# Macaron block: half-weighted token-shift FFN, linear attention, FFN, with layer norms

A Trainium2 kernel in raw Bass, and a series of changes to it. Each change is traced through the code, then its result is given.

The kernel runs 24 units: eight batch rows through a first FFN (units 0 to 7), through linear attention (8 to 15) and through a second FFN (16 to 23), with `X` resident in SBUF. Each compute engine has its own instruction stream that walks `STEPS` from -4 to 24 and, at step s, works on several units in different stages, from `stats_of(s + 4)` down to work on unit s - 1 or s - 2. PE does matmuls and transposes into eight PSUM banks that the FFN and attention phases share; ACT and DVE evacuate those banks, and Pool computes the normalization's scale and shift and the FFN residual sums. Most SBUF stages are rings of two to four buffers indexed by the unit. Semaphores count finished units per stage, through `layers(u)` for the FFNs and `atts(u)` for attention, and in the step loop most cross-engine hand-overs and bank reuses wait on such a count or are ordered behind one.

## The reference

~~~python
import numpy as np
import jax
import jax.numpy as jnp
def _softmax(x, axis=-1):
    return jax.nn.softmax(x, axis=axis)
def _gelu(x):
    return jax.nn.gelu(x, approximate=True)
def _silu(x):
    return jax.nn.silu(x)
def _sigmoid(x):
    return jax.nn.sigmoid(x)
def _layernorm(x, axis=-1, eps=1e-05):
    m = jnp.mean(x, axis=axis, keepdims=True)
    v = jnp.var(x, axis=axis, keepdims=True)
    return (x - m) / jnp.sqrt(v + eps)
def _scatter_add(tgt, idx, src, axis=0):
    return tgt.at[idx].add(src)
def _segment_sum(src, seg, n):
    return jax.ops.segment_sum(src, seg, n)
kernel_name = 'mk_macaron_d1_jaxref_r8_a0e4fb'
def setup_inputs(seed: int=0):
    np.random.seed(seed)
    _w = jnp.asarray
    def _L0_attn_setup():
        import jax, jax.numpy as jnp
        import numpy as np
        HEADS = 16
        def _fm(t):
            return jax.nn.elu(t) + 1.0
        key = jax.random.key(seed)
        ks = jax.random.split(key, 9)
        B, N, D = (4, 1024, 128)
        s = 1.0 / np.sqrt(D)
        return {'x': jax.random.normal(ks[0], (B, N, D), dtype=jnp.float32), 'wq': jax.random.normal(ks[1], (D, D), dtype=jnp.float32) * s, 'bq': jnp.zeros((D,), dtype=jnp.float32), 'wk': jax.random.normal(ks[2], (D, D), dtype=jnp.float32) * s, 'bk': jnp.zeros((D,), dtype=jnp.float32), 'wv': jax.random.normal(ks[3], (D, D), dtype=jnp.float32) * s, 'bv': jnp.zeros((D,), dtype=jnp.float32), 'wo': jax.random.normal(ks[4], (D, D), dtype=jnp.float32) * s, 'bo': jnp.zeros((D,), dtype=jnp.float32)}
    _L0_attn_in = _L0_attn_setup()
    def _L0_ffn_setup():
        import jax, jax.numpy as jnp
        import numpy as np
        DIM = 128
        def _reference_tuple_inner(x, W_r, W_k, W_v, mu_r, mu_k):
            B, T, C = x.shape
            x_prev = jnp.concatenate([jnp.zeros((B, 1, C), x.dtype), x[:, :-1, :]], axis=1)
            xr = mu_r * x + (1.0 - mu_r) * x_prev
            xk = mu_k * x + (1.0 - mu_k) * x_prev
            r = jax.nn.sigmoid(jnp.einsum('btc,dc->btd', xr, W_r))
            k = jnp.einsum('btc,dc->btd', xk, W_k)
            k_act = jnp.square(jax.nn.relu(k))
            out = r * jnp.einsum('btc,dc->btd', k_act, W_v)
            new_state = x[:, -1, :]
            return (out, new_state)
        key = jax.random.key(seed)
        ks = jax.random.split(key, 6)
        B, T, C = (8, 256, DIM)
        x = jax.random.normal(ks[0], (B, T, C), dtype=jnp.float32)
        s = 1.0 / np.sqrt(C)
        W_r = jax.random.uniform(ks[1], (C, C), jnp.float32, -s, s)
        W_k = jax.random.uniform(ks[2], (C, C), jnp.float32, -s, s)
        W_v = jax.random.uniform(ks[3], (C, C), jnp.float32, -s, s)
        mu_r = jax.random.uniform(ks[4], (C,), jnp.float32)
        mu_k = jax.random.uniform(ks[5], (C,), jnp.float32)
        return {'x': x, 'W_r': W_r, 'W_k': W_k, 'W_v': W_v, 'mu_r': mu_r, 'mu_k': mu_k}
    _L0_ffn_in = _L0_ffn_setup()
    _d = {'L0_attn_x': _L0_attn_in['x'], 'L0_attn_wq': _L0_attn_in['wq'], 'L0_attn_bq': _L0_attn_in['bq'], 'L0_attn_wk': _L0_attn_in['wk'], 'L0_attn_bk': _L0_attn_in['bk'], 'L0_attn_wv': _L0_attn_in['wv'], 'L0_attn_bv': _L0_attn_in['bv'], 'L0_attn_wo': _L0_attn_in['wo'], 'L0_attn_bo': _L0_attn_in['bo'], 'L0_ffn_W_r': _L0_ffn_in['W_r'], 'L0_ffn_W_k': _L0_ffn_in['W_k'], 'L0_ffn_W_v': _L0_ffn_in['W_v'], 'L0_ffn_mu_r': _L0_ffn_in['mu_r'], 'L0_ffn_mu_k': _L0_ffn_in['mu_k']}
    _x0 = _d['L0_attn_x']
    _d['L0_attn_x'] = jax.random.normal(jax.random.fold_in(jax.random.key(seed), 1), (8, 512, 128), dtype=_x0.dtype)
    del _x0
    return _d
def reference(L0_attn_x, L0_attn_wq, L0_attn_bq, L0_attn_wk, L0_attn_bk, L0_attn_wv, L0_attn_bv, L0_attn_wo, L0_attn_bo, L0_ffn_W_r, L0_ffn_W_k, L0_ffn_W_v, L0_ffn_mu_r, L0_ffn_mu_k):
    def _L0_attn_ref(x, wq, bq, wk, bk, wv, bv, wo, bo):
        import jax, jax.numpy as jnp
        import numpy as np
        HEADS = 16
        def _fm(t):
            return jax.nn.elu(t) + 1.0
        B, N, D = x.shape
        H = HEADS
        Dh = D // H
        q = _fm((x @ wq + bq).reshape(B, N, H, Dh))
        k = _fm((x @ wk + bk).reshape(B, N, H, Dh))
        v = (x @ wv + bv).reshape(B, N, H, Dh)
        kv = jnp.einsum('bnhd,bnhe->bhde', k, v)
        z = 1.0 / (jnp.einsum('bnhd,bhd->bnh', q, k.sum(axis=1)) + 1e-06)
        scores = jnp.einsum('bnhd,bhde,bnh->bnhe', q, kv, z)
        out = scores.reshape(B, N, D) @ wo + bo
        return out
    def _L0_ffn_ref(x, W_r, W_k, W_v, mu_r, mu_k):
        import jax, jax.numpy as jnp
        import numpy as np
        DIM = 128
        def _reference_tuple_inner(x, W_r, W_k, W_v, mu_r, mu_k):
            B, T, C = x.shape
            x_prev = jnp.concatenate([jnp.zeros((B, 1, C), x.dtype), x[:, :-1, :]], axis=1)
            xr = mu_r * x + (1.0 - mu_r) * x_prev
            xk = mu_k * x + (1.0 - mu_k) * x_prev
            r = jax.nn.sigmoid(jnp.einsum('btc,dc->btd', xr, W_r))
            k = jnp.einsum('btc,dc->btd', xk, W_k)
            k_act = jnp.square(jax.nn.relu(k))
            out = r * jnp.einsum('btc,dc->btd', k_act, W_v)
            new_state = x[:, -1, :]
            return (out, new_state)
        return _reference_tuple_inner(x, W_r, W_k, W_v, mu_r, mu_k)[0]
    x = L0_attn_x
    x = x + 0.5 * _L0_ffn_ref(_layernorm(x, axis=-1), L0_ffn_W_r, L0_ffn_W_k, L0_ffn_W_v, L0_ffn_mu_r, L0_ffn_mu_k)
    x = x + _L0_attn_ref(_layernorm(x, axis=-1), L0_attn_wq, L0_attn_bq, L0_attn_wk, L0_attn_bk, L0_attn_wv, L0_attn_bv, L0_attn_wo, L0_attn_bo)
    x = x + 0.5 * _L0_ffn_ref(_layernorm(x, axis=-1), L0_ffn_W_r, L0_ffn_W_k, L0_ffn_W_v, L0_ffn_mu_r, L0_ffn_mu_k)
    return x
_drawn_inputs = setup_inputs
def setup_inputs(seed=0):
    import zlib
    import numpy as np
    out = dict(_drawn_inputs(seed))
    spreads = {'L0_attn_bq': (0.0, 0.8),
     'L0_attn_bk': (0.0, 0.8),
     'L0_attn_bv': (0.0, 0.1),
     'L0_attn_bo': (0.0, 0.1)}
    factors = {'L0_attn_wq': 3.95, 'L0_ffn_W_r': 3.196, 'L0_ffn_mu_r': 6.319}
    for name, (base, spread) in spreads.items():
        noise = np.random.default_rng([zlib.crc32(name.encode()), seed]).standard_normal(out[name].shape)
        drawn = base * np.exp(spread * noise) if base else spread * noise
        out[name] = jnp.asarray(drawn.astype(out[name].dtype))
    for name, factor in factors.items():
        out[name] = (out[name] * factor).astype(out[name].dtype)
    return out
~~~

## The kernel

This version passes the check below.

~~~python
import numpy as np
import concourse.bass as bass
from concourse import mybir
from contextlib import ExitStack
W_R, W_K, W_V, WQ, WK, WV, WO = range(7)
MU_R, MU_K, BQ, BV = range(4)
BK, BO = range(2)
HEADS = 16
LN_EPS = 1e-5
DEN_EPS = 1e-6
def macaron_block(nc: bass.Bass, x: bass.AP, weights: bass.AP, columns: bass.AP, rows: bass.AP, out: bass.AP):
    fp32 = mybir.dt.float32
    bf16 = mybir.dt.bfloat16
    ALU = mybir.AluOpType
    ACT = mybir.ActivationFunctionType
    B, S, D = x.shape
    P = 128
    T = S // P
    DH = D // HEADS
    assert D == P and S == 512
    UNITS = 3 * B
    MV = nc.vector.BN_AGGR_DIM
    def ffn(u):
        return 0 <= u < B or 2 * B <= u < UNITS
    def att(u):
        return B <= u < 2 * B
    def layers(u):
        return u + 1 if u < B else B if u < 2 * B else u + 1 - B
    def atts(u):
        return min(max(u + 1 - B, 0), B)
    def act_tiles(u):
        return range(1, T) if att(u) else range(2, T)
    ctx = ExitStack()
    with ctx:
        def sb(name, shape, dt=fp32):
            return ctx.enter_context(nc.sbuf_tensor(name, shape, dt))
        def sem(name):
            return ctx.enter_context(nc.semaphore(name))
        X = sb("X", [P, B, T, D])
        W = sb("W", [P, 7, D])
        Wv4 = sb("Wv4", [P, D])
        COL = sb("COL", [P, 4])
        ROW = sb("ROW", [P, 2, D])
        prev_mu = sb("prev_mu", [P, 2])
        bv_heads = sb("bv_heads", [P, D])
        bv_wo = sb("bv_wo", [P, D])
        ident = sb("ident", [P, P])
        head_mask = sb("head_mask", [P, HEADS, DH])
        head_of = sb("head_of", [P, HEADS])
        ones = sb("ones", [P, 1])
        minus_half = sb("minus_half", [P, T])
        third = sb("third", [P, P], bf16)
        bias_k = sb("bias_k", [P, T, D], bf16)
        part = [sb(f"part{n}", [P, D], bf16 if n < 2 else fp32) for n in range(4)]
        def ring(name, n, shape):
            return [sb(f"{name}{i}", shape) for i in range(n)]
        stats = ring("stats", 4, [P, T, nc.vector.BN_STATS_DIM])
        mean_var = ring("mean_var", 4, [P, T, MV])
        var_eps = ring("var_eps", 4, [P, T])
        rstd = ring("rstd", 4, [P, T])
        neg_mean = ring("neg_mean", 4, [P, T])
        shift = ring("shift", 4, [P, T])
        xn = ring("xn", 4, [P, T, D])
        xnT = ring("xnT", 3, [P, S])
        xkT = ring("xkT", 2, [P, S])
        xrT = ring("xrT", 2, [P, S])
        kpos = ring("kpos", 2, [P, S])
        kact = ring("kact", 2, [P, S])
        gate = ring("gate", 2, [P, T, D])
        gated = ring("gated", 2, [P, T, D])
        ek = ring("ek", 2, [P, T, D])
        rk = ring("rk", 2, [P, T, D])
        kf = ring("kf", 2, [P, T, D])
        eq = ring("eq", 2, [P, S])
        rq = ring("rq", 2, [P, S])
        qfT = ring("qfT", 2, [P, S])
        gram = ring("gram", 2, [P, D])
        kf2 = ring("kf2", 2, [P, T // 2, D])
        kf1 = ring("kf1", 2, [P, D])
        ksum = ring("ksum", 2, [P, 1])
        ksum_head = ring("ksum_head", 2, [P, HEADS])
        kvT = ring("kvT", 2, [P, D])
        kvo = ring("kvo", 2, [P, D])
        den = ring("den", 2, [P, T, HEADS])
        z = ring("z", 2, [P, T, HEADS])
        z_wide = ring("z_wide", 2, [P, T, HEADS, DH])
        qzT = ring("qzT", 2, [P, S])
        bank = [ctx.enter_context(nc.psum_tensor(f"bank{i}", [P, 512], fp32)) for i in range(8)]
        bank_T = bank[0:2]
        bank_K, bank_R, bank_V = bank[2:4], bank[4:6], bank[6:8]
        bank_k, bank_q, bank_d = bank[2], bank[4], bank[6]
        bank_g, bank_z, bank_o = bank[3], bank[5], bank[7]
        x_loaded = [sem(f"x_loaded{c}") for c in range(B)]
        consts_loaded = sem("consts_loaded")
        id_made = sem("id_made")
        masks_made = sem("masks_made")
        pool_step = sem("pool_step")
        bias_ready = sem("bias_ready")
        bias_step = sem("bias_step")
        setup_done = sem("setup_done")
        stats_done = sem("stats_done")
        mean_var_ready = sem("mean_var_ready")
        var_eps_done = sem("var_eps_done")
        rstd_ready = sem("rstd_ready")
        xn_ready = sem("xn_ready")
        t_ready = sem("t_ready")
        xnT_ready = sem("xnT_ready")
        mu_x_ready = sem("mu_x_ready")
        shift_ready = sem("shift_ready")
        xn_act_ready = sem("xn_act_ready")
        bo_added = sem("bo_added")
        kf2_done = sem("kf2_done")
        kf1_ready = sem("kf1_ready")
        bv_wo_ps_ready = sem("bv_wo_ps_ready")
        bv_wo_ready = sem("bv_wo_ready")
        xk_ready = sem("xk_ready")
        xr_ready = sem("xr_ready")
        k_ready = sem("k_ready")
        r_ready = sem("r_ready")
        kpos_done = sem("kpos_done")
        kact_ready = sem("kact_ready")
        gate_ready = sem("gate_ready")
        v_ready = sem("v_ready")
        gated_ready = sem("gated_ready")
        x_gated = sem("x_gated")
        ak_ready = sem("ak_ready")
        aq_ready = sem("aq_ready")
        ek_ready = sem("ek_ready")
        eq_ready = sem("eq_ready")
        kf_ready = sem("kf_ready")
        qf_ready = sem("qf_ready")
        gram_ps_ready = sem("gram_ps_ready")
        ksum_ps_ready = sem("ksum_ps_ready")
        gram_ready = sem("gram_ready")
        ksum_ready = sem("ksum_ready")
        kvT_ps_ready = sem("kvT_ps_ready")
        kvT_ready = sem("kvT_ready")
        den_ps_ready = sem("den_ps_ready")
        den_done = sem("den_done")
        z_ready = sem("z_ready")
        z_wide_ready = sem("z_wide_ready")
        zT_ready = sem("zT_ready")
        kvo_ps_ready = sem("kvo_ps_ready")
        kvo_ready = sem("kvo_ready")
        qz_ready = sem("qz_ready")
        o_ready = sem("o_ready")
        x_attended = sem("x_attended")
        stored = sem("stored")
        N_CONST = 3
        STEPS = range(-4, UNITS + 1)
        block = ctx.enter_context(nc.Block())
        def tiles(ap):
            return ap.rearrange("(t p) d -> p t d", p=P)
        @block.sync
        def _(sp):
            for c in range(B):
                sp.dma_start(X[:, c], tiles(x[c])).then_inc(x_loaded[c], 16)
            for c in range(B):
                sp.wait_ge(x_gated, B + c + 1)
                sp.dma_start(tiles(out[c]), X[:, c]).then_inc(stored, 16)
            sp.wait_ge(stored, 16 * B)
        @block.gpsimd
        def _(pool):
            nc.gpsimd.memset(ident[:], 0.0).then_inc(pool_step, 1)
            nc.gpsimd.memset(minus_half[:], -0.5).then_inc(pool_step, 1)
            pool.wait_ge(pool_step, 2)
            nc.gpsimd.affine_select(out=ident[:], in_=ident[:], compare_op=ALU.not_equal, fill=1.0, base=0,
                                    pattern=[[-1, P]], channel_multiplier=1).then_inc(id_made, 1)
            def rstd_of(u):
                r = u % 4
                pool.wait_ge(mean_var_ready, u + 1)
                if u >= 4:
                    pool.wait_ge(xn_act_ready, u - 3)
                nc.gpsimd.tensor_scalar(var_eps[r][:], mean_var[r][:, :, 1], 1.0, LN_EPS, ALU.mult,
                                        ALU.add).then_inc(var_eps_done, 1)
                nc.gpsimd.tensor_scalar(neg_mean[r][:], mean_var[r][:, :, 0], -1.0, 0.0, ALU.mult, ALU.add)
                pool.wait_ge(var_eps_done, u + 1)
                nc.gpsimd.tensor_tensor(rstd[r][:], var_eps[r][:], minus_half[:], ALU.pow).then_inc(rstd_ready, 1)
                pool.wait_ge(rstd_ready, u + 1)
                nc.gpsimd.tensor_tensor(shift[r][:], neg_mean[r][:], rstd[r][:], ALU.mult).then_inc(shift_ready, 1)
            def add_bo(u):
                pool.wait_ge(xn_ready, u + 1)
                pool.wait_ge(xn_act_ready, u + 1)
                bo = ROW[:, BO, :].unsqueeze(1).to_broadcast([P, T, D])
                nc.gpsimd.tensor_tensor(X[:, u % B], X[:, u % B], bo, ALU.add).then_inc(bo_added, 1)
            def sum_kf(u):
                n = atts(u)
                k = kf[u % 2]
                pool.wait_ge(kf_ready, n)
                if n > 2:
                    pool.wait_ge(ksum_ps_ready, n - 2)
                nc.gpsimd.tensor_tensor(kf2[u % 2][:], k[:, 0:T // 2, :], k[:, T // 2:T, :], ALU.add).then_inc(kf2_done, 1)
                pool.wait_ge(kf2_done, n)
                nc.gpsimd.tensor_tensor(kf1[u % 2][:], kf2[u % 2][:, 0, :], kf2[u % 2][:, 1, :],
                                        ALU.add).then_inc(kf1_ready, 1)
            def add_gated(u):
                pool.wait_ge(gated_ready, layers(u))
                nc.gpsimd.tensor_tensor(X[:, u % B], X[:, u % B], gated[u % 2][:], ALU.add).then_inc(x_gated, 1)
            def masks():
                nc.gpsimd.memset(head_mask[:], 1.0).then_inc(pool_step, 1)
                nc.gpsimd.memset(head_of[:], 1.0).then_inc(pool_step, 1)
                pool.wait_ge(pool_step, 4)
                for lo in range(2):
                    base, sign = ((0, 1), (DH - 1, -1))[lo]
                    nc.gpsimd.affine_select(out=head_mask[:], in_=head_mask[:], compare_op=ALU.is_ge, fill=0.0,
                                            base=base, pattern=[[-sign * DH, HEADS], [0, DH]],
                                            channel_multiplier=sign).then_inc(masks_made, 1)
                    nc.gpsimd.affine_select(out=head_of[:], in_=head_of[:], compare_op=ALU.is_ge, fill=0.0,
                                            base=base, pattern=[[-sign * DH, HEADS]],
                                            channel_multiplier=sign).then_inc(masks_made, 1)
                    pool.wait_ge(masks_made, 2 * lo + 2)
            masks()
            for s in STEPS:
                if att(s - 1):
                    sum_kf(s - 1)
                if ffn(s - 1):
                    add_gated(s - 1)
                if 0 <= s + 4 < UNITS:
                    rstd_of(s + 4)
                if s == 0:
                    pool.wait_ge(consts_loaded, 16 * N_CONST)
                if att(s + 2):
                    add_bo(s + 2)
        @block.scalar
        def _(act):
            act.dma_start(COL[:], columns).then_inc(consts_loaded, 16)
            act.dma_start(W[:], weights.rearrange("(i p) d -> p i d", p=P)).then_inc(consts_loaded, 16)
            act.dma_start(ROW[:], rows.partition_broadcast(P)).then_inc(consts_loaded, 16)
            def normalize(u):
                r, c = u % 4, u % B
                act.wait_ge(shift_ready, u + 1)
                if u >= 4:
                    act.wait_ge(t_ready, u - 3)
                    if att(u - 4):
                        act.wait_ge(gram_ps_ready, atts(u - 4))
                for t in act_tiles(u):
                    last = nc.scalar.activation(xn[r][:, t, :], X[:, c, t, :], ACT.Identity,
                                                bias=shift[r][:, t:t + 1], scale=rstd[r][:, t:t + 1])
                last.then_inc(xn_act_ready, 1)
            def take_xnT(u):
                act.wait_ge(t_ready, u + 1)
                if att(u):
                    if atts(u) > 3:
                        act.wait_ge(aq_ready, atts(u) - 3)
                    nc.scalar.activation(xnT[u % 3][:], bank_T[u % 2][:], ACT.Copy).then_inc(xnT_ready, 1)
                else:
                    if layers(u) > 2:
                        act.wait_ge(k_ready, layers(u) - 2)
                        act.wait_ge(r_ready, layers(u) - 2)
                    nc.scalar.activation(xkT[u % 2][:], bank_T[u % 2][:], ACT.Copy, scale=COL[:, MU_K:MU_K + 1])
                    nc.scalar.activation(xrT[u % 2][:], bank_T[u % 2][:], ACT.Copy,
                                         scale=COL[:, MU_R:MU_R + 1]).then_inc(mu_x_ready, 1)
            def relu_k(u):
                n = layers(u)
                act.wait_ge(k_ready, n)
                if n > 2:
                    act.wait_ge(kact_ready, n - 2)
                nc.scalar.activation(kpos[u % 2][:], bank_K[u % 2][:], ACT.Relu).then_inc(kpos_done, 1)
            def square_k(u):
                n = layers(u)
                act.wait_ge(kpos_done, n)
                if n > 2:
                    act.wait_ge(v_ready, n - 2)
                nc.scalar.activation(kact[u % 2][:], kpos[u % 2][:], ACT.Square).then_inc(kact_ready, 1)
            def gate_of(u):
                n = layers(u)
                act.wait_ge(r_ready, n)
                if n > 2:
                    act.wait_ge(gated_ready, n - 2)
                nc.scalar.activation(gate[u % 2][:].rearrange("p t d -> p (t d)"), bank_R[u % 2][:], ACT.Tanh,
                                     scale=0.5).then_inc(gate_ready, 1)
            def features_k(u):
                n = atts(u)
                act.wait_ge(ak_ready, n)
                if n > 2:
                    act.wait_ge(kf_ready, n - 2)
                flat = [r[u % 2][:].rearrange("p t d -> p (t d)") for r in (ek, rk)]
                nc.scalar.activation(flat[0], bank_k[:], ACT.Exp)
                nc.scalar.activation(flat[1], bank_k[:], ACT.Relu).then_inc(ek_ready, 1)
            def features_q(u):
                n = atts(u)
                act.wait_ge(aq_ready, n)
                if n > 2:
                    act.wait_ge(qf_ready, n - 2)
                nc.scalar.activation(eq[u % 2][:], bank_q[:], ACT.Exp, bias=COL[:, BQ:BQ + 1])
                nc.scalar.activation(rq[u % 2][:], bank_q[:], ACT.Relu, bias=COL[:, BQ:BQ + 1]).then_inc(eq_ready, 1)
            def widen_z(u):
                n = atts(u)
                act.wait_ge(z_ready, n)
                if n > 2:
                    act.wait_ge(zT_ready, n - 2)
                nc.scalar.activation(z_wide[u % 2][:].rearrange("p t h e -> p (t h) e"),
                                     z[u % 2][:].rearrange("p t h -> p (t h)").unsqueeze(2).to_broadcast([P, T * HEADS, DH]),
                                     ACT.Copy).then_inc(z_wide_ready, 1)
            def take_gram(u):
                n = atts(u)
                act.wait_ge(gram_ps_ready, n)
                nc.scalar.activation(gram[u % 2][:], bank_g[:, 0:D], ACT.Copy).then_inc(gram_ready, 1)
            for s in STEPS:
                if s == -2:
                    act.wait_ge(consts_loaded, 16 * N_CONST)
                if 0 <= s + 3 < UNITS:
                    normalize(s + 3)
                if ffn(s):
                    relu_k(s)
                    square_k(s)
                    gate_of(s)
                if att(s):
                    features_k(s)
                    features_q(s)
                if att(s - 1):
                    widen_z(s - 1)
                if 0 <= s + 2 < UNITS:
                    take_xnT(s + 2)
                if att(s):
                    take_gram(s)
        @block.vector
        def _(dve):
            nc.vector.memset(ones[:], 1.0)
            nc.vector.memset(third[:], 1.0 / 32).then_inc(setup_done, 1)
            def stats_of(u):
                r, c = u % 4, u % B
                if u < B:
                    dve.wait_ge(x_loaded[c], 16)
                elif u < 2 * B:
                    dve.wait_ge(x_gated, c + 1)
                else:
                    dve.wait_ge(x_attended, c + 1)
                if u >= 4:
                    dve.wait_ge(shift_ready, u - 3)
                for t in range(T):
                    last = nc.vector.bn_stats(stats[r][:, t, :], X[:, c, t, :])
                last.then_inc(stats_done, 1)
                dve.wait_ge(stats_done, u + 1)
                for t in range(T):
                    last = nc.vector.bn_aggr(mean_var[r][:, t, :], stats[r][:, t, :])
                last.then_inc(mean_var_ready, 1)
            def normalize(u):
                r, c = u % 4, u % B
                dve.wait_ge(rstd_ready, u + 1)
                if u >= 4:
                    dve.wait_ge(t_ready, u - 3)
                    if att(u - 4):
                        dve.wait_ge(gram_ps_ready, atts(u - 4))
                for t in range(T):
                    if t in act_tiles(u):
                        continue
                    last = nc.vector.tensor_scalar(xn[r][:, t, :], X[:, c, t, :], mean_var[r][:, t, 0:1],
                                                   rstd[r][:, t:t + 1], ALU.subtract, ALU.mult)
                last.then_inc(xn_ready, 1)
            def mix(u):
                n = layers(u)
                dve.wait_ge(mu_x_ready, n)
                prev = bank_T[u % 2][:, 0:S - 1]
                for mixed, m, ready in ((xkT, MU_K, xk_ready), (xrT, MU_R, xr_ready)):
                    rest = mixed[u % 2][:, 1:S]
                    nc.vector.scalar_tensor_tensor(out=rest, in0=prev, scalar=prev_mu[:, m:m + 1], in1=rest,
                                                   op0=ALU.mult, op1=ALU.add).then_inc(ready, 1)
            def gate_values(u):
                n = layers(u)
                dve.wait_ge(v_ready, n)
                dve.wait_ge(gate_ready, n)
                if n > 2:
                    dve.wait_ge(x_gated, n - 2)
                nc.vector.scalar_tensor_tensor(out=gated[u % 2][:].rearrange("p t d -> p (t d)"),
                                               in0=gate[u % 2][:].rearrange("p t d -> p (t d)"), scalar=1.0,
                                               in1=bank_V[u % 2][:], op0=ALU.add, op1=ALU.mult).then_inc(gated_ready, 1)
            def features_k(u):
                n = atts(u)
                dve.wait_ge(ek_ready, n)
                if n > 2:
                    dve.wait_ge(gram_ps_ready, n - 2)
                    dve.wait_ge(kf2_done, n - 2)
                nc.vector.scalar_tensor_tensor(out=kf[u % 2][:], in0=ek[u % 2][:], scalar=1.0, in1=rk[u % 2][:],
                                               op0=ALU.min, op1=ALU.add).then_inc(kf_ready, 1)
            def features_q(u):
                n = atts(u)
                dve.wait_ge(eq_ready, n)
                nc.vector.scalar_tensor_tensor(out=qfT[u % 2][:], in0=eq[u % 2][:], scalar=1.0, in1=rq[u % 2][:],
                                               op0=ALU.min, op1=ALU.add).then_inc(qf_ready, 1)
            def spread_ksum(u):
                n = atts(u)
                dve.wait_ge(ksum_ps_ready, n)
                nc.vector.tensor_copy(ksum[u % 2][:], bank_d[:, 0:1])
                nc.vector.tensor_scalar(ksum_head[u % 2][:], head_of[:], bank_d[:, 0:1], None,
                                        ALU.mult).then_inc(ksum_ready, 1)
            def take_kvo(u):
                n = atts(u)
                dve.wait_ge(kvo_ps_ready, n)
                dve.wait_ge(ksum_ready, n)
                nc.vector.scalar_tensor_tensor(out=kvo[u % 2][:], in0=bv_wo[:], scalar=ksum[u % 2][:], in1=bank_g[:, 0:D],
                                               op0=ALU.mult, op1=ALU.add).then_inc(kvo_ready, 1)
            def mask_kv(u):
                n = atts(u)
                dve.wait_ge(kvT_ps_ready, n)
                nc.vector.tensor_tensor(kvT[u % 2][:], bank_g[:, 0:D], head_mask[:].rearrange("p h e -> p (h e)"),
                                        ALU.mult).then_inc(kvT_ready, 1)
            def z_of(u):
                n = atts(u)
                dve.wait_ge(den_ps_ready, n)
                nc.vector.tensor_scalar(den[u % 2][:].rearrange("p t h -> p (t h)"), bank_d[:, 64:64 + T * HEADS],
                                        DEN_EPS, None, ALU.add).then_inc(den_done, 1)
                dve.wait_ge(den_done, n)
                nc.vector.reciprocal(z[u % 2][:], den[u % 2][:]).then_inc(z_ready, 1)
            def scale_q(u):
                n = atts(u)
                dve.wait_ge(zT_ready, n)
                nc.vector.tensor_tensor(qzT[u % 2][:], qfT[u % 2][:], bank_z[:], ALU.mult).then_inc(qz_ready, 1)
            def add_attended(u):
                n = atts(u)
                dve.wait_ge(o_ready, n)
                dve.wait_ge(bo_added, n)
                xc = X[:, u % B].rearrange("p t d -> p (t d)")
                nc.vector.tensor_tensor(xc, xc, bank_o[:], ALU.add).then_inc(x_attended, 1)
            def split_bk():
                a, b, rest, rest2 = part
                R = ROW[:, BK, :]
                nc.vector.tensor_copy(a[:], R).then_inc(bias_step, 1)
                dve.wait_ge(bias_step, 1)
                nc.vector.tensor_tensor(rest[:], R, a[:], ALU.subtract).then_inc(bias_step, 1)
                dve.wait_ge(bias_step, 2)
                nc.vector.tensor_copy(b[:], rest[:]).then_inc(bias_step, 1)
                dve.wait_ge(bias_step, 3)
                nc.vector.tensor_tensor(rest2[:], rest[:], b[:], ALU.subtract).then_inc(bias_step, 1)
                dve.wait_ge(bias_step, 4)
                for q, p in enumerate((a, b, rest2)):
                    rows32 = slice(32 * q, 32 * q + 32)
                    nc.vector.tensor_copy(bias_k[rows32], p[rows32].unsqueeze(1).to_broadcast([32, T, D]))
                nc.vector.memset(bias_k[96:128], 0.0).then_inc(bias_ready, 1)
            for s in STEPS:
                if s == -2:
                    dve.wait_ge(consts_loaded, 16 * N_CONST)
                    nc.vector.tensor_scalar(prev_mu[:], COL[:, 0:2], -1.0, 1.0, ALU.mult, ALU.add)
                    nc.vector.tensor_scalar(Wv4[:], W[:, W_V, :], 0.25, None, ALU.mult).then_inc(setup_done, 1)
                    dve.wait_ge(masks_made, 4)
                    nc.vector.tensor_scalar(bv_heads[:], head_mask[:].rearrange("p h e -> p (h e)"), COL[:, BV:BV + 1],
                                            None, ALU.mult).then_inc(setup_done, 1)
                if s == -1:
                    dve.wait_ge(setup_done, 3)
                if s == 0:
                    split_bk()
                if s == 1:
                    dve.wait_ge(bv_wo_ps_ready, 1)
                    nc.vector.tensor_copy(bv_wo[:], bank[7][:, 0:D]).then_inc(bv_wo_ready, 1)
                if att(s - 2):
                    scale_q(s - 2)
                if att(s - 1):
                    mask_kv(s - 1)
                if ffn(s + 1):
                    mix(s + 1)
                if 0 <= s + 4 < UNITS:
                    stats_of(s + 4)
                if att(s - 1):
                    spread_ksum(s - 1)
                    take_kvo(s - 1)
                if 0 <= s + 3 < UNITS:
                    normalize(s + 3)
                if att(s):
                    features_k(s)
                if att(s - 1):
                    z_of(s - 1)
                if att(s):
                    features_q(s)
                if att(s - 2):
                    add_attended(s - 2)
                if ffn(s):
                    gate_values(s)
        @block.tensor
        def _(pe):
            def transpose_x(u):
                pe.wait_ge(xn_ready, u + 1)
                pe.wait_ge(xn_act_ready, u + 1)
                if u >= 2:
                    if ffn(u - 2):
                        pe.wait_ge(xr_ready, layers(u - 2))
                    else:
                        pe.wait_ge(xnT_ready, atts(u - 2))
                for t in range(T):
                    last = nc.tensor.transpose(bank_T[u % 2][:, t * P:(t + 1) * P], xn[u % 4][:, t, :], ident[:])
                last.then_inc(t_ready, 1)
            def ffn_k(u):
                n = layers(u)
                pe.wait_ge(xk_ready, n)
                if n > 2:
                    pe.wait_ge(kpos_done, n - 2)
                if u == 2 * B:
                    pe.wait_ge(ek_ready, B)
                if u == 2 * B + 1:
                    pe.wait_ge(kvo_ready, B)
                nc.tensor.matmul(bank_K[u % 2][:], W[:, W_K, :], xkT[u % 2][:], start=True, stop=True).then_inc(k_ready, 1)
            def ffn_r(u):
                n = layers(u)
                pe.wait_ge(xr_ready, n)
                if n > 2:
                    pe.wait_ge(gate_ready, n - 2)
                if u == 2 * B:
                    pe.wait_ge(eq_ready, B)
                if u == 2 * B + 1:
                    pe.wait_ge(qz_ready, B)
                for t in range(T):
                    last = nc.tensor.matmul(bank_R[u % 2][:, t * P:(t + 1) * P], xrT[u % 2][:, t * P:(t + 1) * P],
                                            W[:, W_R, :], start=True, stop=True)
                last.then_inc(r_ready, 1)
            def ffn_v(u):
                n = layers(u)
                pe.wait_ge(kact_ready, n)
                if n > 2:
                    pe.wait_ge(gated_ready, n - 2)
                if u == 2 * B:
                    pe.wait_ge(den_done, B)
                if u == 1:
                    pe.wait_ge(bv_wo_ready, 1)
                if u == 2 * B + 1:
                    pe.wait_ge(x_attended, B)
                for t in range(T):
                    last = nc.tensor.matmul(bank_V[u % 2][:, t * P:(t + 1) * P], kact[u % 2][:, t * P:(t + 1) * P],
                                            Wv4[:], start=True, stop=True)
                last.then_inc(v_ready, 1)
            def att_k(u):
                n = atts(u)
                pe.wait_ge(xnT_ready, n)
                if n == 1:
                    pe.wait_ge(bias_ready, 1)
                    pe.wait_ge(kpos_done, B - 1)
                if n > 1:
                    pe.wait_ge(ek_ready, n - 1)
                nc.tensor.matmul(bank_k[:], third[:], bias_k[:].rearrange("p t d -> p (t d)"), start=True, stop=False)
                for t in range(T):
                    last = nc.tensor.matmul(bank_k[:, t * P:(t + 1) * P], xnT[u % 3][:, t * P:(t + 1) * P],
                                            W[:, WK, :], start=False, stop=(t == T - 1))
                last.then_inc(ak_ready, 1)
            def att_q(u):
                n = atts(u)
                if n == 1:
                    pe.wait_ge(gate_ready, B - 1)
                if n > 1:
                    pe.wait_ge(eq_ready, n - 1)
                nc.tensor.matmul(bank_q[:], W[:, WQ, :], xnT[u % 3][:], start=True, stop=True).then_inc(aq_ready, 1)
            def att_gram(u):
                n = atts(u)
                pe.wait_ge(kf_ready, n)
                if n == 1:
                    pe.wait_ge(kpos_done, B)
                if n > 1:
                    pe.wait_ge(kvo_ready, n - 1)
                for t in range(T):
                    last = nc.tensor.matmul(bank_g[:, 0:D], xn[u % 4][:, t, :], kf[u % 2][:, t, :],
                                            start=(t == 0), stop=(t == T - 1))
                last.then_inc(gram_ps_ready, 1)
            def att_ksum(u):
                n = atts(u)
                pe.wait_ge(kf1_ready, n)
                if n == 1:
                    pe.wait_ge(gated_ready, B - 1)
                if n > 1:
                    pe.wait_ge(den_done, n - 1)
                nc.tensor.matmul(bank_d[:, 0:1], kf1[u % 2][:], ones[:], start=True, stop=True).then_inc(ksum_ps_ready, 1)
            def att_kv(u):
                n = atts(u)
                pe.wait_ge(gram_ready, n)
                nc.tensor.matmul(bank_g[:, 0:D], W[:, WV, :], gram[u % 2][:], start=True, stop=True).then_inc(kvT_ps_ready, 1)
            def att_den(u):
                n = atts(u)
                pe.wait_ge(qf_ready, n)
                pe.wait_ge(ksum_ready, n)
                for t in range(T):
                    last = nc.tensor.matmul(bank_d[:, 64 + t * HEADS:64 + (t + 1) * HEADS],
                                            qfT[u % 2][:, t * P:(t + 1) * P], ksum_head[u % 2][:], start=True, stop=True)
                last.then_inc(den_ps_ready, 1)
            def att_z(u):
                n = atts(u)
                pe.wait_ge(z_wide_ready, n)
                if n == 1:
                    pe.wait_ge(gate_ready, B)
                if n > 1:
                    pe.wait_ge(qz_ready, n - 1)
                for t in range(T):
                    last = nc.tensor.transpose(bank_z[:, t * P:(t + 1) * P],
                                               z_wide[u % 2][:, t].rearrange("p h e -> p (h e)"), ident[:])
                last.then_inc(zT_ready, 1)
            def att_kvo(u):
                n = atts(u)
                pe.wait_ge(kvT_ready, n)
                nc.tensor.matmul(bank_g[:, 0:D], kvT[u % 2][:], W[:, WO, :], start=True, stop=True).then_inc(kvo_ps_ready, 1)
            def att_out(u):
                n = atts(u)
                pe.wait_ge(kvo_ready, n)
                pe.wait_ge(qz_ready, n)
                if n == 1:
                    pe.wait_ge(gated_ready, B)
                if n > 1:
                    pe.wait_ge(x_attended, n - 1)
                for t in range(T):
                    last = nc.tensor.matmul(bank_o[:, t * P:(t + 1) * P], qzT[u % 2][:, t * P:(t + 1) * P],
                                            kvo[u % 2][:], start=True, stop=True)
                last.then_inc(o_ready, 1)
            pe.wait_ge(id_made, 1)
            for s in STEPS:
                if s == 0:
                    pe.wait_ge(setup_done, 3)
                    nc.tensor.matmul(bank[7][:, 0:D], bv_heads[:], W[:, WO, :], start=True, stop=True).then_inc(bv_wo_ps_ready, 1)
                if att(s - 1):
                    att_kv(s - 1)
                if ffn(s):
                    ffn_k(s)
                    ffn_r(s)
                if att(s):
                    att_k(s)
                if att(s - 1):
                    att_ksum(s - 1)
                    att_kvo(s - 1)
                if att(s):
                    att_q(s)
                if att(s - 1):
                    att_den(s - 1)
                if att(s - 2):
                    att_out(s - 2)
                if 0 <= s + 2 < UNITS:
                    transpose_x(s + 2)
                if ffn(s):
                    ffn_v(s)
                if att(s):
                    att_gram(s)
                if att(s - 1):
                    att_z(s - 1)
def kernel(**inputs):
    import concourse.bacc as bacc
    from concourse.bass_utils import run_bass_kernel_spmd as run
    given = {k: np.ascontiguousarray(v) for k, v in inputs.items()}
    arrays = {
        "x": given["L0_attn_x"],
        "weights": np.concatenate([given[f"L0_ffn_{n}"].T for n in ("W_r", "W_k", "W_v")]
                                  + [given[f"L0_attn_{n}"] for n in ("wq", "wk", "wv", "wo")], axis=0),
        "columns": np.stack([given["L0_ffn_mu_r"], given["L0_ffn_mu_k"], given["L0_attn_bq"], given["L0_attn_bv"]],
                            axis=1),
        "rows": np.stack([given["L0_attn_bk"], given["L0_attn_bo"]], axis=0),
    }
    arrays = {k: np.ascontiguousarray(v) for k, v in arrays.items()}
    nc = bacc.Bacc("TRN2", target_bir_lowering=False, num_devices=1)
    args = [nc.dram_tensor(k, v.shape, mybir.dt.from_np(v.dtype), kind="ExternalInput").ap() for k, v in arrays.items()]
    out = nc.dram_tensor("out", arrays["x"].shape, mybir.dt.float32, kind="ExternalOutput").ap()
    macaron_block(nc, *args, out)
    r = run(nc, [arrays], core_ids=[0])
    return r.results[0]["out"]
~~~

## The check

Each version is built for the chip and then run in the instruction-level simulator with its race detector on. The run must end, and the outputs must be finite and agree with the reference within bounds. A version can fail by a data race (a PSUM bank conflict among them), a semaphore race, a deadlock, NaN or inf, wrong values, a read of memory that it has not written, or a refusal by the build. The simulator fills memory that was never written with NaN and refuses most reads of bytes that still belong to an earlier tile.

## Change 1, to the kernel above

~~~diff
--- before.py
+++ after.py
@@ -299,8 +299,6 @@
             for s in STEPS:
                 if s == -2:
                     act.wait_ge(consts_loaded, 16 * N_CONST)
-                if 0 <= s + 3 < UNITS:
-                    normalize(s + 3)
                 if ffn(s):
                     relu_k(s)
                     square_k(s)
@@ -308,12 +306,14 @@
                 if att(s):
                     features_k(s)
                     features_q(s)
-                if att(s - 1):
-                    widen_z(s - 1)
                 if 0 <= s + 2 < UNITS:
                     take_xnT(s + 2)
                 if att(s):
                     take_gram(s)
+                if att(s - 1):
+                    widen_z(s - 1)
+                if 0 <= s + 3 < UNITS:
+                    normalize(s + 3)
         @block.vector
         def _(dve):
             nc.vector.memset(ones[:], 1.0)
@@ -442,29 +442,29 @@
                 if s == 1:
                     dve.wait_ge(bv_wo_ps_ready, 1)
                     nc.vector.tensor_copy(bv_wo[:], bank[7][:, 0:D]).then_inc(bv_wo_ready, 1)
-                if att(s - 2):
-                    scale_q(s - 2)
                 if att(s - 1):
                     mask_kv(s - 1)
                 if ffn(s + 1):
                     mix(s + 1)
+                if att(s):
+                    features_k(s)
+                if att(s - 1):
+                    spread_ksum(s - 1)
+                    take_kvo(s - 1)
                 if 0 <= s + 4 < UNITS:
                     stats_of(s + 4)
-                if att(s - 1):
-                    spread_ksum(s - 1)
-                    take_kvo(s - 1)
-                if 0 <= s + 3 < UNITS:
-                    normalize(s + 3)
-                if att(s):
-                    features_k(s)
                 if att(s - 1):
                     z_of(s - 1)
                 if att(s):
                     features_q(s)
-                if att(s - 2):
-                    add_attended(s - 2)
+                if att(s - 1):
+                    scale_q(s - 1)
+                if 0 <= s + 3 < UNITS:
+                    normalize(s + 3)
                 if ffn(s):
                     gate_values(s)
+                if att(s - 1):
+                    add_attended(s - 1)
         @block.tensor
         def _(pe):
             def transpose_x(u):
@@ -531,8 +531,6 @@
                 last.then_inc(ak_ready, 1)
             def att_q(u):
                 n = atts(u)
-                if n == 1:
-                    pe.wait_ge(gate_ready, B - 1)
                 if n > 1:
                     pe.wait_ge(eq_ready, n - 1)
                 nc.tensor.matmul(bank_q[:], W[:, WQ, :], xnT[u % 3][:], start=True, stop=True).then_inc(aq_ready, 1)
@@ -540,7 +538,8 @@
                 n = atts(u)
                 pe.wait_ge(kf_ready, n)
                 if n == 1:
-                    pe.wait_ge(kpos_done, B)
+                    pe.wait_ge(gated_ready, B)
+                    pe.wait_ge(gate_ready, B)
                 if n > 1:
                     pe.wait_ge(kvo_ready, n - 1)
                 for t in range(T):
@@ -550,8 +549,6 @@
             def att_ksum(u):
                 n = atts(u)
                 pe.wait_ge(kf1_ready, n)
-                if n == 1:
-                    pe.wait_ge(gated_ready, B - 1)
                 if n > 1:
                     pe.wait_ge(den_done, n - 1)
                 nc.tensor.matmul(bank_d[:, 0:1], kf1[u % 2][:], ones[:], start=True, stop=True).then_inc(ksum_ps_ready, 1)
@@ -613,8 +610,6 @@
                     att_q(s)
                 if att(s - 1):
                     att_den(s - 1)
-                if att(s - 2):
-                    att_out(s - 2)
                 if 0 <= s + 2 < UNITS:
                     transpose_x(s + 2)
                 if ffn(s):
@@ -623,6 +618,7 @@
                     att_gram(s)
                 if att(s - 1):
                     att_z(s - 1)
+                    att_out(s - 1)
 def kernel(**inputs):
     import concourse.bacc as bacc
     from concourse.bass_utils import run_bass_kernel_spmd as run
~~~

The change reorders the ACT, DVE and PE steps, runs `scale_q`, `att_out` and `add_attended` one step sooner, and moves several first-unit waits into `att_gram`. Two things are to be checked: whether `gate_of` has finished reading `bank[4]` before the first `att_q` writes it, and whether `widen_z`, `att_z` and `scale_q` can each get their semaphores in the new orders.

`bank_q` is `bank[4]`, which is also `bank_R[0]`, so its last first-phase reader is `gate_of(6)`, on ACT at step 6. The first `att_q` is unit 8 at step 8, behind `att_k(8)`, whose `pe.wait_ge(xnT_ready, n)` needs 1. That count comes from `take_xnT(8)`, which ACT issues at step 6 after `gate_of(6)`. The Trainium skill's PSUM page calls ScalarE's queue a strict FIFO, so the read is over before `att_q` writes. The `gated_ready` 8 that `att_gram(8)` waits for also covers `bank[6]`, which `att_ksum(8)` writes at step 9, and its `gate_ready` 8 comes after `relu_k(7)` on ACT, which covers `bank[3]`.

At step s ACT issues `take_gram(s)`, then `widen_z(s - 1)`. `take_gram(s)` needs `att_gram(s)`, which PE issues before `att_z(s - 1)`. `att_gram(s)` needs `features_k(s)` and `take_kvo(s - 1)`, both ahead of `scale_q(s - 1)` on DVE; at unit 8 it needs, in place of `take_kvo`, counts of 8 that `gate_of(7)` and `gate_values(7)` give at step 7.

`widen_z(s - 1)` needs `z_of(s - 1)`, also ahead of `scale_q(s - 1)` and fed by `att_den(s - 1)`, ahead of `att_gram(s)`. Then `z_wide_ready` releases `att_z`, and `zT_ready` releases `scale_q`; none of these waits points backwards.

Verdict: it passes the check.

Result: the version passed the check.

## Change 2, on top of change 1

~~~diff
--- before.py
+++ after.py
@@ -531,6 +531,8 @@
                 last.then_inc(ak_ready, 1)
             def att_q(u):
                 n = atts(u)
+                if n == 1:
+                    pe.wait_ge(gate_ready, B - 1)
                 if n > 1:
                     pe.wait_ge(eq_ready, n - 1)
                 nc.tensor.matmul(bank_q[:], W[:, WQ, :], xnT[u % 3][:], start=True, stop=True).then_inc(aq_ready, 1)
@@ -538,8 +540,7 @@
                 n = atts(u)
                 pe.wait_ge(kf_ready, n)
                 if n == 1:
-                    pe.wait_ge(gated_ready, B)
-                    pe.wait_ge(gate_ready, B)
+                    pe.wait_ge(kpos_done, B)
                 if n > 1:
                     pe.wait_ge(kvo_ready, n - 1)
                 for t in range(T):
@@ -549,6 +550,8 @@
             def att_ksum(u):
                 n = atts(u)
                 pe.wait_ge(kf1_ready, n)
+                if n == 1:
+                    pe.wait_ge(gated_ready, B - 1)
                 if n > 1:
                     pe.wait_ge(den_done, n - 1)
                 nc.tensor.matmul(bank_d[:, 0:1], kf1[u % 2][:], ones[:], start=True, stop=True).then_inc(ksum_ps_ready, 1)
@@ -567,8 +570,6 @@
             def att_z(u):
                 n = atts(u)
                 pe.wait_ge(z_wide_ready, n)
-                if n == 1:
-                    pe.wait_ge(gate_ready, B)
                 if n > 1:
                     pe.wait_ge(qz_ready, n - 1)
                 for t in range(T):
@@ -583,8 +584,6 @@
                 n = atts(u)
                 pe.wait_ge(kvo_ready, n)
                 pe.wait_ge(qz_ready, n)
-                if n == 1:
-                    pe.wait_ge(gated_ready, B)
                 if n > 1:
                     pe.wait_ge(x_attended, n - 1)
                 for t in range(T):
~~~

The change puts the first-unit waits back in `att_q`, `att_gram` and `att_ksum` and drops those in `att_z` and `att_out`. Two things are to be checked: whether the last `gate_of` read of `bank[5]` is ordered before the first `att_z` write, and whether the last `gate_values` read of `bank[7]` is ordered before the first `att_out` write.

`bank_z` is `bank[5]`, the same bank as `bank_R[1]`, last read in the first FFN phase by `gate_of(7)`. On DVE, `gate_values(7)` stops at `dve.wait_ge(gate_ready, n)` with n = 8 until that read completes. DVE issues `z_of(8)` two steps later; its `z_ready` releases `widen_z(8)`, whose `z_wide_ready` releases `att_z(8)`. The write therefore follows the read.

`bank_o` is `bank[7]`, also `bank_V[1]`, last read before attention by `gate_values(7)`, which brings `gated_ready` to 8. Pool's `add_gated(7)` at step 8 waits for that 8, and `sum_kf(8)` follows it at step 9. `att_ksum(8)` waits for the `kf1_ready` that `sum_kf(8)` adds, and `att_out(8)` stands later in the same PE step. The read is ordered before the write.

The restored waits ask for 7 of `gate_ready`, 8 of `kpos_done` and 7 of `gated_ready`. `gate_of(6)`, `relu_k(7)` and `gate_values(6)` supply them from PE work of steps 6 and 7, before any attention matmul, so none closes a circle.

Verdict: it passes the check.

Result: the version passed the check.

## Change 3, on top of change 2

~~~diff
--- before.py
+++ after.py
@@ -486,7 +486,7 @@
                 if u == 2 * B:
                     pe.wait_ge(ek_ready, B)
                 if u == 2 * B + 1:
-                    pe.wait_ge(kvo_ready, B)
+                    pe.wait_ge(eq_ready, B)
                 nc.tensor.matmul(bank_K[u % 2][:], W[:, W_K, :], xkT[u % 2][:], start=True, stop=True).then_inc(k_ready, 1)
             def ffn_r(u):
                 n = layers(u)
@@ -570,6 +570,8 @@
             def att_z(u):
                 n = atts(u)
                 pe.wait_ge(z_wide_ready, n)
+                if n == 1:
+                    pe.wait_ge(gate_ready, B)
                 if n > 1:
                     pe.wait_ge(qz_ready, n - 1)
                 for t in range(T):
@@ -584,6 +586,8 @@
                 n = atts(u)
                 pe.wait_ge(kvo_ready, n)
                 pe.wait_ge(qz_ready, n)
+                if n == 1:
+                    pe.wait_ge(gated_ready, B)
                 if n > 1:
                     pe.wait_ge(x_attended, n - 1)
                 for t in range(T):
~~~

The change makes `ffn_k` at unit `2 * B + 1` wait on `eq_ready` instead of `kvo_ready`, and adds first-unit waits to `att_z` and `att_out`. Two things are to be checked: whether the last `take_kvo` read of `bank[3]` is ordered before that `ffn_k` write, and whether `gate_ready` and `gated_ready` reach `B` without needing PE work behind the added waits.

`bank_g` and `bank_K[1]` are both `bank[3]`. Its last attention reader is `take_kvo(15)` on DVE at step 16, which raises `kvo_ready` to 8. On PE, `att_out(15)` also belongs to step 16 and begins with `pe.wait_ge(kvo_ready, n)`, n = 8. `ffn_k(17)` comes in step 17 of the same stream, so PE has already seen the count of 8 when it reaches that matmul. The read is ordered before the write without the replaced wait. The new one, `eq_ready` at 8, is met by ACT's `features_q(15)` in step 15.

For n = 1 the added waits sit in `att_z(8)` and `att_out(8)`, both in PE step 9. `gate_ready` reaches 8 with `gate_of(7)`, which needs `r_ready` 8 from `ffn_r(7)` and `gated_ready` 6. `gated_ready` reaches 8 with `gate_values(7)`, which needs `v_ready` 8 from `ffn_v(7)`, that `gate_ready`, and `x_gated` 6 from `add_gated(5)`. All the PE work is in step 7 or earlier, ahead of both waits, so both are satisfied.

Verdict: it passes the check.

Result: the version passed the check.

## Change 4, on top of change 2

~~~diff
--- before.py
+++ after.py
@@ -570,6 +570,8 @@
             def att_z(u):
                 n = atts(u)
                 pe.wait_ge(z_wide_ready, n)
+                if n == 1:
+                    pe.wait_ge(gate_ready, B)
                 if n > 1:
                     pe.wait_ge(qz_ready, n - 1)
                 for t in range(T):
@@ -611,12 +613,13 @@
                     att_den(s - 1)
                 if 0 <= s + 2 < UNITS:
                     transpose_x(s + 2)
+                if att(s - 1):
+                    att_z(s - 1)
                 if ffn(s):
                     ffn_v(s)
                 if att(s):
                     att_gram(s)
                 if att(s - 1):
-                    att_z(s - 1)
                     att_out(s - 1)
 def kernel(**inputs):
     import concourse.bacc as bacc
~~~

The change adds a first-unit wait on `gate_ready` to `att_z` and issues `att_z(s - 1)` ahead of `ffn_v(s)` and `att_gram(s)`. Two things are to be checked: whether ACT can reach `widen_z(s - 1)` without PE work issued after `att_z(s - 1)`, and whether `gate_ready` reaches `B` before the first `att_z` without such work.

ACT's step order with s = 9 is `features_k(9)`, `features_q(9)`, `take_xnT(11)`, `take_gram(9)`, `widen_z(8)`. The first three need `att_k(9)`, `att_q(9)` and `transpose_x(11)`, all ahead of `att_z(8)` on PE. `take_gram(9)` waits for `gram_ps_ready` to reach 2, and `att_gram(8)` has given only 1. The other count is the last matmul of `att_gram(9)`, which PE now issues after `att_z(8)`.

`att_z(8)` first executes `pe.wait_ge(z_wide_ready, n)` with n = 1. The only stage that adds to `z_wide_ready` is `widen_z`, and `widen_z(8)` is behind `take_gram(9)` on ACT. PE therefore holds `att_gram(9)` while it waits for ACT, and ACT holds `widen_z(8)` while it waits for `att_gram(9)`.

`gate_ready` reaches 8 through `gate_of(7)` in ACT step 7, fed by `ffn_r(7)` in PE step 7. The added wait is thus satisfiable, but it stands after the `z_wide_ready` wait and is never reached. The circle between PE and ACT is closed, and the run deadlocks.

Verdict: it deadlocks.

Result: the version deadlocked.

~~~text
DeadlockException: Deadlock detected!
simulate(): machine quiescent with 8 timeline(s) still parked — deadlock:
  Core 0: PE waits for ACT, ACT waits for PE.
  Core 0: PE is stuck at I-1731 (EventSemaphore, just before kernel.py:578): z_wide_ready (Sem155) is 0 and must be >= 1. ACT I-559 (Activation, kernel.py:292) would add 1, but comes 1 instruction after I-557, where ACT is stuck; 7 more instructions would add to it.
  Core 0: ACT is stuck at I-557 (Activation, kernel.py:298): gram_ps_ready (Sem146) is 1 and must be >= 2. PE I-1741 (Matmult, kernel.py:547) would add 1, but comes 9 instructions after I-1731, where PE is stuck; 6 more instructions would add to it.
[cut]
~~~
